# A change to a kernel

A Trainium2 kernel in Tile for eight cores. Each change is traced through the code before it is run; then its result is given, and at the end why.

## The inputs

From the reference program:

~~~python
kernel_name = 'mk_perceiver_d1_seqx_r2_522e7c'
~~~

The reference program's inputs, by name, type and shape, before any split over the cores:

~~~text
x: bfloat16 [1, 256, 512]
ctx_1024: bfloat16 [1, 25088, 512]
L0_xattn_Wq: bfloat16 [512, 512]
L0_xattn_Wk: bfloat16 [512, 512]
L0_xattn_Wv: bfloat16 [512, 512]
L0_xattn_gq: bfloat16 [32]
L0_xattn_bq: bfloat16 [32]
L0_xattn_gk: bfloat16 [32]
L0_xattn_bk: bfloat16 [32]
L0_xattn_Wp: bfloat16 [512, 512]
L0_xattn_bp: bfloat16 [512]
L0_attn_qkv_w: bfloat16 [512, 1536]
L0_attn_qkv_b: bfloat16 [1536]
L0_attn_out_w: bfloat16 [512, 512]
L0_attn_out_b: bfloat16 [512]
L0_ffn_ln_g: bfloat16 [512]
L0_ffn_ln_b: bfloat16 [512]
L0_ffn_router_w: bfloat16 [512, 8]
L0_ffn_up_W: bfloat16 [8, 512, 2048]
L0_ffn_up_b: bfloat16 [8, 2048]
L0_ffn_down_W: bfloat16 [8, 2048, 512]
L0_ffn_down_b: bfloat16 [8, 512]
L0_ffn_spec0_W: bfloat16 [2, 2048, 2048]
L0_ffn_spec0_b: bfloat16 [2, 2048]
L0_ffn_ln0_g: bfloat16 [2, 2048]
L0_ffn_ln0_b: bfloat16 [2, 2048]
L0_ffn_spec1a_W: bfloat16 [2, 2048, 1024]
L0_ffn_spec1a_b: bfloat16 [2, 1024]
L0_ffn_spec1b_W: bfloat16 [2, 1024, 2048]
L0_ffn_spec1b_b: bfloat16 [2, 2048]
L0_ffn_ln1_g: bfloat16 [2, 2048]
L0_ffn_ln1_b: bfloat16 [2, 2048]
L0_ffn_spec2_W: bfloat16 [2, 2048, 2048]
L0_ffn_spec2_b: bfloat16 [2, 2048]
~~~

## The kernel

This version passes the check below. Parts that the changes do not touch are left out, as marked.

~~~python
from contextlib import ExitStack
import ml_dtypes
import numpy as np
import concourse.bass as bass
from concourse import mybir
BF = mybir.dt.bfloat16
F32 = mybir.dt.float32
I32 = mybir.dt.int32
ACT = mybir.ActivationFunctionType
OP = mybir.AluOpType
ALL = ("core_a", "core_b", "hbm")
GRP = [list(range(8))]
AX = mybir.AxisListType.X
def input_shard_spec():
    p = "L0_ffn_"
    s = {"ctx_1024": (None, ALL, None)}
    s[p + "up_W"] = (None, None, ALL)
    s[p + "up_b"] = (None, ALL)
    s[p + "down_W"] = (None, ALL, None)
    for n in ("spec0_W", "spec1a_W", "spec1b_W", "spec2_W"):
        s[p + n] = (None, None, ALL)
    for n in ("spec0_b", "ln0_g", "ln0_b", "spec1a_b", "spec1b_b", "ln1_g", "ln1_b", "spec2_b"):
        s[p + n] = (None, ALL)
    return s
def kernel(tc, ins, outs):
    nc = tc.nc
    V, S, P, G, D = nc.vector, nc.scalar, nc.tensor, nc.gpsimd, nc.sync
    pid = nc.sync.partition_id()
    f = lambda n: ins["L0_ffn_" + n]
    xa = lambda n: ins["L0_xattn_" + n]
    la = lambda n: ins["L0_attn_" + n]
    x, ctx, out = ins["x"], ins["ctx_1024"], outs[0]
    cen = np.zeros((128, 128), np.float32)
    for g in range(4):
# ... lines 35 to 46 left out
    with es:
        W = es.enter_context(tc.sbuf_pool(name="persist", bufs=1))
        def T(shape, dt=BF, name=None):
            return W.tile(shape, dt, name=name)
        def rsqrt(pool, xin, yout, shape, iters, tag, flat=False):
            y = pool.tile(shape, F32, name=tag + "_y", tag=tag + "_y")
            t = pool.tile(shape, F32, name=tag + "_t", tag=tag + "_t")
            fl = (lambda a: a.rearrange("p a b -> p (a b)")) if flat else (lambda a: a)
            xin, yout, y, t = fl(xin), fl(yout), fl(y[:]), fl(t[:])
            V.tensor_scalar(y.bitcast(I32), xin.bitcast(I32), -0.5, float(0x5F3759DF), OP.mult, OP.add)
            for i in range(iters):
                V.scalar_tensor_tensor(t, y, -0.5, y, OP.mult, OP.mult)
                V.tensor_mul(t, t, xin)
                V.scalar_tensor_tensor(yout if i == iters - 1 else y, t, 1.5, y, OP.add, OP.mult)
        wkT, wvT = T([128, 4, 512], name="wkT"), T([128, 4, 512], name="wvT")
        wpT = T([128, 4, 512], name="wpT")
        qT = T([128, 4, 256], name="qT")
        q3 = T([128, 4, 256], name="q3")
        ones = T([128, 128], name="ones")
# ... lines 66 to 80 left out
        idf = T([128, 128], F32, name="idf")
        osb = T([128, 8, 4, 32], name="osb")
        mw = {n: T([128, 8 if n in ("up", "down") else 2, k, w], name=n) for n, k, w in
              (("up", 4, 256), ("spec1a", 16, 128), ("spec0", 16, 256), ("spec1b", 8, 256), ("spec2", 16, 256), ("down", 2, 512))}
        R = {}
# ... lines 86 to 88 left out
        A = st1.enter_context(tc.sbuf_pool(name="s1", bufs=1))
        ps0 = ExitStack()
        P0 = ps0.enter_context(tc.psum_pool(name="ps0", bufs=1))
        xn_ = A.tile([128, 2, 512], BF, name="xnat")
        wk_n = A.tile([128, 4, 512], BF, name="wk_n")
        wq_n = A.tile([128, 4, 512], BF, name="wq_n", tag="wq_n", bufs=1)
        gr = A.tile([4, 4, 32], BF, name="gr")
        rows = A.tile([80, 128], BF, name="rows")
        cT = [A.tile([128, 4, 512], BF, name="cT%d" % c, tag="cT", bufs=3) for c in range(6)]
        cTs = A.tile([128, 4, 128], BF, name="cTs")
        V.memset(ones[:], 1.0)
        S.activation(dum[:], ones[0:1, 0:1], ACT.Sigmoid)
        S.dma_start(out=cstt[:], in_=cst_d[:])
        S.dma_start(out=xn_[:], in_=x[0].rearrange("(t p) c -> p t c", p=128))
        D.dma_start(out=wq_n[:], in_=xa("Wq").rearrange("(o p) c -> p o c", p=128))
        D.dma_start(out=wk_n[:], in_=xa("Wk").rearrange("(o p) c -> p o c", p=128))
        def load_chunk(c):
            D.dma_start_transpose(out=cT[c][:], in_=ctx[0, 512 * c:512 * c + 512])
        load_chunk(0)
        D.dma_start_transpose(out=wvT[:], in_=xa("Wv")[:])
        load_chunk(1)
        for i, n in enumerate(("gq", "bq", "gk", "bk")):
            S.dma_start(out=gr[i:i + 1], in_=xa(n).rearrange("(a b d) -> a b d", a=1, b=1).to_broadcast([1, 4, 32]))
        V.memset(onesf[:], 1.0 / 512)
        G.memset(q3[:], 0.0)
        G.memset(cTs[:], 0.0)
        def mt(dt=F32, name="mt"):
            return P0.tile([128, 512] if dt == F32 else [128, 4, 128], dt, name=name, tag="mt", bufs=8)
        wqT = A.tile([128, 4, 512], BF, name="wqT")
        def prep_w(nat, dst):
            for c in range(4):
                ps = mt()
                for o in range(4):
                    P.matmul(ps[:, o * 128:o * 128 + 128], lhsT=nat[:, o, c * 128:c * 128 + 128], rhs=cent, start=True, stop=True)
                (V.tensor_copy if c % 2 else S.copy)(dst[:, c], ps[:])
        xst = A.tile([128, 2, 6], F32, name="xst")
        xmv = A.tile([128, 2, 2], F32, name="xmv")
        xln = A.tile([128, 2, 512], BF, name="xln")
        xlT = A.tile([128, 4, 256], BF, name="xlT")
# ... lines 128 to 131 left out
        for t in range(2):
            V.tensor_scalar(xln[:, t], xn_[:, t], xmv[:, t, 0:1], None, OP.subtract)
        prep_w(wq_n, wqT)
        for t in range(2):
            ps = mt(BF)
            for c in range(4):
                P.transpose(ps[:, c], xln[:, t, c * 128:c * 128 + 128], ident)
            V.tensor_copy(xlT[:, :, t * 128:t * 128 + 128], ps[:])
        ss4 = A.tile([128, 4, 16], F32, name="ss4")
        sq4 = A.tile([128, 4, 512], BF, name="sq4")
        r4 = A.tile([128, 4, 16], F32, name="r4")
        n4 = A.tile([128, 4, 512], BF, name="n4", tag="wq_n", bufs=1)
        p4 = []
        for t in range(2):
            ps = mt()
            for c in range(4):
                P.matmul(ps[:], lhsT=xlT[:, c, t * 128:t * 128 + 128], rhs=wqT[:, c], start=c == 0, stop=c == 3)
            S.activation(sq4[:, t], ps[:], ACT.Square)
            p4.append(ps)
        prep_w(wk_n, wkT)
        def cTile(t):
            return cTs[:] if t == 24 else cT[t // 4][:, :, (t % 4) * 128:(t % 4) * 128 + 128]
        for t in range(2):
            ps = mt()
            for c in range(4):
                P.matmul(ps[:], lhsT=cTile(t)[:, c], rhs=wkT[:, c], start=c == 0, stop=c == 3)
            S.activation(sq4[:, 2 + t], ps[:], ACT.Square)
            p4.append(ps)
        h32 = lambda a: a.rearrange("p (h d) -> p h d", d=32)
        xve = A.tile([128, 2], F32, name="xve")
        V.tensor_scalar(xve[:], xmv[:, :, 1], 1e-5, 1e-5, OP.add, OP.mult)
        for h in range(2):
            V.tensor_reduce(out=ss4[:, 2 * h:2 * h + 2], in_=sq4[:, 2 * h:2 * h + 2].rearrange("p t (h d) -> p t h d", d=32), axis=AX, op=OP.add)
        for t in range(2):
            V.tensor_scalar(ss4[:, t], ss4[:, t], 1 / 32, xve[:, t:t + 1], OP.mult, OP.add)
        V.tensor_scalar(ss4[:, 2:], ss4[:, 2:], 1 / 32, 1e-5, OP.mult, OP.add)
        rsqrt(A, ss4[:], r4[:], [128, 4, 16], 2, "r4", flat=True)
        for t in range(4):
            V.tensor_tensor(out=h32(n4[:, t]), in0=h32(p4[t][:]), in1=r4[:, t].unsqueeze(2).to_broadcast([128, 16, 32]), op=OP.mult)
        gps = mt(BF, "gps")
        P.transpose(gps[:, 0, :4], gr[:].rearrange("a b d -> a (b d)"), ident[:4, :4])
        V.tensor_copy(gcol[:], gps[:, 0, :4])
        V.tensor_scalar(gqs[:], gcol[:, 0:2], 32 ** -0.5, None, OP.mult)
        gk, bk = gcol[:, 2:3], gcol[:, 3:4]
        kh_t, v_t, kc_t = {}, {}, {}
        def khtile(t):
            kh_t[t] = A.tile([128, 4, 128], BF, name="kh%d" % t, tag="kh", bufs=5)
            return kh_t[t]
        for t in range(4):
            ps = mt(BF)
            for j in range(4):
                P.transpose(ps[:, j], n4[:, t, j * 128:j * 128 + 128], ident)
            if t < 2:
                V.tensor_scalar(qT[:, :, t * 128:t * 128 + 128], ps[:], gqs[:, 0:1], gqs[:, 1:2], OP.mult, OP.add)
                S.copy(q3[96:128, :, t * 128:t * 128 + 128], qT[96:128, :, t * 128:t * 128 + 128])
            else:
                V.tensor_scalar(khtile(t - 2)[:], ps[:], gk, bk, OP.mult, OP.add)
        ps0.close()
        PS = st1.enter_context(tc.psum_pool(name="ps1", bufs=1, reuse_waits="tile"))
        SR = PS.tile([128, 5, 512], F32, name="SR")
        OT = PS.tile([128, 4, 256], F32, name="OT")
        def kv(t, w, name):
            ps = PS.tile([128, 512], F32, name="kvp", tag="kvp", bufs=1)
            for c in range(4):
                P.matmul(ps[:], lhsT=cTile(t)[:, c], rhs=w[:, c], start=c == 0, stop=c == 3)
            o = A.tile([128, 512], BF, name=name, tag=name, bufs=4 if name == "vv" else 6)
            V.tensor_copy(o[:], ps[:])
            return o
        def k_step(t):
            kc_t[t] = kv(t, wkT, "kc")
            sq = A.tile([128, 512], BF, name="sq%d" % t, tag="sq", bufs=3)
            G.tensor_mul(sq[:], kc_t[t][:], kc_t[t][:])
            return sq
        def v_step(t):
            v_t[t] = kv(t, wvT, "vv")
        def k_red(sq, ss, i):
            V.tensor_reduce(out=ss[:, i], in_=h32(sq[:]), axis=AX, op=OP.add)
        def newton_ops(ss, rs, n):
            y = A.tile([128, n, 16], F32, name="ny", tag="ny", bufs=2)
            u = A.tile([128, n, 16], F32, name="nu", tag="nu", bufs=2)
            fl = lambda a: a.rearrange("p a b -> p (a b)")
            x_, y_, u_ = fl(ss[:]), fl(y[:]), fl(u[:])
            ops = [lambda: V.tensor_scalar(x_, x_, 1 / 32, 1e-5, OP.mult, OP.add),
                   lambda: V.tensor_scalar(y_.bitcast(I32), x_.bitcast(I32), -0.5, float(0x5F3759DF), OP.mult, OP.add)]
            for i in range(2):
                ops += [lambda: V.scalar_tensor_tensor(u_, y_, -0.5, y_, OP.mult, OP.mult),
                        lambda: V.tensor_mul(u_, u_, x_),
                        lambda i=i: V.scalar_tensor_tensor(fl(rs[:]) if i else y_, u_, 1.5, y_, OP.add, OP.mult)]
            return ops
        def k_norm(t, rs, i):
            kn = A.tile([128, 512], BF, name="kn%d" % t, tag="kn", bufs=3)
            G.tensor_tensor(out=h32(kn[:]), in0=h32(kc_t[t][:]), in1=rs[:, i].unsqueeze(2).to_broadcast([128, 16, 32]), op=OP.mult)
            kr = A.tile([128, 4, 128], BF, name="kr%d" % t, tag="kr", bufs=4)
            D.dma_start_transpose(out=kr[:], in_=kn[:])
            return kr
        def k_fin(t, kr):
            V.tensor_scalar(khtile(t)[:], kr[:], gk, bk, OP.mult, OP.add)
        pos = [0]
        ats = {}
        def s_row(h):
            t, jp = divmod(h, 2)
            pos[0] = (4 * h) % 5
            for jj in range(2):
                for g in range(3):
                    b, j = (pos[0] + g) % 5, 2 * jp + jj
                    P.matmul(SR[:, b, jj * 256:jj * 256 + 256], lhsT=kh_t[t][32 * g:32 * g + 32, j], rhs=qT[32 * g:32 * g + 32, j],
                             start=True, stop=True, tile_position=(32 * g, 0))
        def s_full(h):
            t, jp = divmod(h, 2)
            b = (pos[0] + 3) % 5
            for jj in range(2):
                P.matmul(SR[:, b, jj * 256:jj * 256 + 256], lhsT=kh_t[t][:, 2 * jp + jj], rhs=q3[:, 2 * jp + jj], start=True, stop=True)
        def sig(h):
            at = ats[h] = A.tile([128, 4, 512], BF, name="at%d" % h, tag="at", bufs=4)
            g = 0
            while g < 4:
                b = (pos[0] + g) % 5
                n = 2 if (g == 0 and b + 1 < 5) or (g == 1 and pos[0] == 4) else 1
                S.activation(at[:, g:g + n], SR[:, b:b + n], ACT.Sigmoid)
                g += n
        def av(h):
            t, jp = divmod(h, 2)
            for jj in range(2):
                for g in range(4):
                    j = 2 * jp + jj
                    P.matmul(OT[32 * g:32 * g + 32, j], lhsT=v_t[t][:, (4 * j + g) * 32:(4 * j + g) * 32 + 32],
                             rhs=ats[h][:, g, jj * 256:jj * 256 + 256], start=t == 0 and jj == 0, stop=t == 24,
                             tile_position=(0, 32 * g), skip_group_check=True)
        def load_rest():
            n = 0
            yield lambda: D.dma_start(out=xown[:], in_=x[0, bass.ds(pid * 32, 32), :])
            for key, ap in (("bp", xa("bp").rearrange("(a p) -> a p", p=128)),
                            ("qkb", la("qkv_b")[0:1024].rearrange("(a p) -> a p", p=128)),
                            ("ob", la("out_b").rearrange("(a p) -> a p", p=128)),
                            ("lng", f("ln_g").rearrange("(a p) -> a p", p=128)),
                            ("lnb", f("ln_b").rearrange("(a p) -> a p", p=128)),
                            *[(k, f(k).rearrange("e (i p) -> (e i) p", p=128)) for k in
                              ("up_b", "spec0_b", "ln0_g", "ln0_b", "spec1a_b", "spec1b_b", "ln1_g", "ln1_b", "spec2_b")]):
                m = ap.shape[0]
                yield lambda n=n, m=m, ap=ap: D.dma_start(out=rows[n:n + m], in_=ap)
                R[key] = n
                n += m
            R["n"] = n
            yield lambda: D.dma_start(out=vb[:], in_=la("qkv_b")[1024:1536].rearrange("(a c) -> a c", a=1))
            yield lambda: D.dma_start(out=mask[:], in_=msk_d[bass.ds(pid, 1)].rearrange("a p h q -> (a p) h q"))
            yield lambda: D.dma_start(out=idf[:], in_=idf_d[:])
            yield lambda: D.dma_start(out=rw[:], in_=f("router_w").rearrange("(c p) e -> p c e", p=128))
            yield lambda: D.dma_start(out=dnb[:], in_=f("down_b")[:])
            yield lambda: D.dma_start_transpose(out=wpT[:], in_=xa("Wp")[:])
            for h in range(2):
                yield lambda h=h: D.dma_start(out=qkvw[:, 2 * h:2 * h + 2], in_=la("qkv_w")[256 * h:256 * h + 256].rearrange("(c p) n -> p c n", p=128))
            yield lambda: D.dma_start(out=outw[:], in_=la("out_w").rearrange("(c p) n -> p c n", p=128))
            for e in range(0, 8, 2):
                yield lambda e=e: D.dma_start(out=mw["up"][:, e], in_=f("up_W")[e].rearrange("(c p) n -> p c n", p=128))
                yield lambda e=e: D.dma_start(out=mw["up"][:, e + 1], in_=f("up_W")[e + 1].rearrange("(c p) n -> p c n", p=128))
            for n, h in (("spec1a", 1), ("spec0", 2), ("spec1b", 1), ("spec2", 2)):
                k = mw[n].shape[2] // h
                for e in range(2):
                    for i in range(h):
                        yield lambda n=n, e=e, i=i, k=k: D.dma_start(out=mw[n][:, e, i * k:i * k + k], in_=f(n + "_W")[e, i * k * 128:(i + 1) * k * 128].rearrange("(k p) n -> p k n", p=128))
            for e in range(8):
                yield lambda e=e: D.dma_start(out=mw["down"][:, e], in_=f("down_W")[e].rearrange("(i p) n -> p i n", p=128))
        loads = list(load_rest())
        li = [0]
        def next_load(n=1):
            for _ in range(n):
                if li[0] < len(loads):
                    loads[li[0]]()
                    li[0] += 1
        LA = 6
        v_step(0)
        v_step(1)
        D.dma_start_transpose(out=cTs[:, :, :64], in_=ctx[0, 3072:3136])
        pend = {}
        sqs = {}
        def pair_tiles(a):
            return [t for t in (a, a + 1) if t < 25]
        for a in (2, 4):
            for t in pair_tiles(a):
                sqs[t] = k_step(t)
            ss = A.tile([128, 2, 16], F32, name="ss%d" % a, tag="ss", bufs=2)
            for i, t in enumerate(pair_tiles(a)):
                k_red(sqs[t], ss, i)
            rs = A.tile([128, 2, 16], BF, name="rs%d" % a, tag="rs", bufs=2)
            for o in newton_ops(ss, rs, 2):
                o()
            for i, t in enumerate(pair_tiles(a)):
                k_fin_kr = k_norm(t, rs, i)
                pend[t] = k_fin_kr
        nops, ss_cur, prevp = [], None, None
        fin_q = [2, 3, 4, 5]
        for h in range(50):
            t, jp = divmod(h, 2)
            if h % 4 == 0:
                if prevp is not None:
                    rs_new = A.tile([128, 2, 16], BF, name="rsl%d" % h, tag="rs", bufs=2)
                    nops = newton_ops(prevp[1], rs_new, 2)
                    npair = (prevp[0], rs_new)
                else:
                    npair = None
                a = t + LA
                ss_cur = A.tile([128, 2, 16], F32, name="ssl%d" % h, tag="ss", bufs=2) if a < 25 else None
                if ss_cur is not None and a == 24:
                    V.memset(ss_cur[:], 32.0)
            s_row(h)
            if h >= 2:
                av(h - 2)
            s_full(h)
            sig(h)
            if h % 4 in (0, 1):
                for o in nops[4 * (h % 4):4 * (h % 4) + 2]:
                    o()
            if jp == 0 and t + LA < 25:
                sqs[t + LA] = k_step(t + LA)
            if jp == 1 and t + 2 < 25:
                v_step(t + 2)
            if h % 4 in (0, 1):
                for o in nops[4 * (h % 4) + 2:4 * (h % 4) + 4]:
                    o()
            if jp == 1 and t + LA < 25:
                k_red(sqs[t + LA], ss_cur, t % 2)
            if h % 4 in (2, 3) and npair is not None:
                tt = npair[0] + h % 4 - 2
                if tt < 25:
                    pend[tt] = k_norm(tt, npair[1], h % 4 - 2)
                    fin_q.append(tt)
            if fin_q and (h < 4 or h % 4 in (0, 1)):
                if fin_q[0] in pend and fin_q[0] <= t + 5:
                    tt = fin_q.pop(0)
                    k_fin(tt, pend[tt])
            if h % 4 == 3:
                prevp = (t - 1 + LA, ss_cur) if ss_cur is not None else None
                nops = []
                npair = None
            if h % 8 == 1 and h // 8 + 2 < 6:
                load_chunk(h // 8 + 2)
            next_load(2 if h < 16 else 1 if h < 48 else 99)
            if h == 24:
                n = R["n"]
                ps = PS.tile([128, 4, 128], BF, name="rowps", tag="kvp", bufs=1)
                P.transpose(ps[:, 0, :n], rows[:n], ident[:n, :n])
                V.tensor_copy(cols[:, :n], ps[:, 0, :n])
            if h == 26:
                ps = PS.tile([128, 4, 128], BF, name="xops", tag="kvp", bufs=1)
                for c in range(4):
                    P.transpose(ps[:, c, :32], xown[:, c * 128:c * 128 + 128], ident[:32, :32])
                V.tensor_tensor(out=xTp[:], in0=ps[:, :, :32], in1=cols[:, R["bp"]:R["bp"] + 4].unsqueeze(2).to_broadcast([128, 4, 32]), op=OP.add)
        av(48)
        av(49)
        def col(k, i=0, m=1):
            return cols[:, R[k] + i:R[k] + i + m]
        V.tensor_copy(osb[:, :, 0:2].rearrange("p s j q -> p j s q"), OT[:, 0:2].rearrange("p j (s q) -> p j s q", s=8))
        S.copy(osb[:, :, 2:4].rearrange("p s j q -> p j s q"), OT[:, 2:4].rearrange("p j (s q) -> p j s q", s=8))
        S.activation(dum[:], osb[0:1, 0, 3, 0:1], ACT.Exp)
        st1.close()
        def bcast(pairs, kind):
            with tc.collective(replica_groups=GRP, shared_outs=[d for d, _, _ in pairs], sems=1) as cc:
                (r,) = cc.sems
                tot = 0
                for d, s, pat in pairs:
                    kw = dict(sizes=pat[1]) if pat[1] else {}
                    kw[kind] = pat[0]
                    tot += cc.remote_dma_broadcast_einops(d, s, remote_sem=r, **kw)
                cc.wait_inc(r, tot, acquire=[d for d, _, _ in pairs])
        AG = ("R p f -> S p R f", None)
        A2A = ("R p S f -> S p R f", None)
        PT_ = ExitStack()
        B = PT_.enter_context(tc.sbuf_pool(name="s2", bufs=1))
        PT = PT_.enter_context(tc.psum_pool(name="ps2", bufs=1))
        oall = B.tile([128, 8, 128], BF, name="oall")
        bcast([(oall[:], osb[:].rearrange("p s j q -> p s (j q)"), A2A)], "rearrange")
        def pt(name, tag="pt", shape=(128, 4, 32), dt=F32, bufs=2):
            return PT.tile(list(shape), dt, name=name, tag=tag, bufs=bufs)
        def reduce8(src, name):
            ps = pt(name)
            for r in range(8):
                P.matmul(ps[:].rearrange("p j q -> p (j q)"), lhsT=ident, rhs=src[:, r], start=r == 0, stop=r == 7)
            return ps
        ps = reduce8(oall, "osum")
        oT = B.tile([128, 4, 32], BF, name="oT")
        V.tensor_copy(oT[:], ps[:])
        def proj(w, n, src, name, off=0):
            ps = pt(name, tag="pj", shape=(128, n, 32), bufs=1)
            for o in range(n):
                for c in range(4):
                    P.matmul(ps[:, o], lhsT=w[:, c, off + o * 128:off + o * 128 + 128], rhs=src[:, c],
                             start=o == 0 and c == 0, stop=c == 3, skip_group_check=True)
            return ps
        ps = proj(wpT, 4, oT, "wp")
        x1 = B.tile([128, 4, 32], F32, name="x1")
        V.tensor_tensor(out=x1[:], in0=ps[:], in1=xTp[:], op=OP.add)
        def lnT(src, name):
# ... lines 424 to 426 left out
            d = B.tile([128, 4, 32], F32, name=name + "d")
            V.tensor_tensor(out=d[:], in0=src[:], in1=ps[:].unsqueeze(1).to_broadcast([128, 4, 32]), op=OP.subtract)
            q = B.tile([128, 4, 32], F32, name=name + "q")
            V.tensor_mul(q[:], d[:], d[:])
# ... lines 431 to 433 left out
            ve = B.tile([128, 32], F32, name=name + "ve")
            V.tensor_scalar(ve[:], ps[:], 1e-5, None, OP.add)
            r = B.tile([128, 32], F32, name=name + "r")
            rsqrt(B, ve[:], r[:], [128, 32], 3, name + "n")
            return d, r, ve
        def bc4(a):
            return a.unsqueeze(1).to_broadcast([128, 4, 32])
        d1, r1, _ = lnT(x1, "l1")
        xl = B.tile([128, 4, 32], BF, name="xl")
        V.tensor_tensor(out=xl[:], in0=d1[:], in1=bc4(r1[:]), op=OP.mult)
        ps = proj(qkvw, 8, xl, "qk")
        z = B.tile([128, 8, 32], F32, name="z")
        V.tensor_tensor(out=z[:], in0=ps[:], in1=col("qkb", 0, 8).unsqueeze(2).to_broadcast([128, 8, 32]), op=OP.add)
# ... lines 447 to 450 left out
        va = B.tile([32, 16, 33], BF, name="va")
        V.memset(va[:, :, 32:], 1.0)
        S.copy(va[:, :, :32], vps[:].rearrange("p (h d) -> p h d", d=32))
        zn = B.tile([128, 8, 32], F32, name="zn")
        V.tensor_scalar(zn[:], z[:], 0.0, None, OP.min)
        ze = B.tile([128, 8, 32], F32, name="ze")
        S.activation(ze[:], zn[:], ACT.Exp)
        S.activation(dum[:], ze[0:1, 0, 0:1], ACT.Gelu)
        qk = B.tile([128, 8, 32], BF, name="qk")
        V.scalar_tensor_tensor(qk[:].rearrange("p a b -> p (a b)"), z[:].rearrange("p a b -> p (a b)"), 0.0,
                               ze[:].rearrange("p a b -> p (a b)"), OP.max, OP.add)
        kall = B.tile([128, 8, 4, 32], BF, name="kall")
        vaug = B.tile([128, 2, 16, 33], BF, name="vaug")
# ... lines 464 to 466 left out
        kst = B.tile([128, 4, 2, 8, 16], BF, name="kst")
# ... lines 468 to 471 left out
        scs = B.tile([128, 4, 4, 2, 32], BF, name="scs")
        av = pt("av", tag="vps", shape=(128, 4, 33), bufs=1)
# ... lines 474 to 485 left out
        nr = B.tile([128, 4, 1], F32, name="nr")
        V.tensor_scalar(nr[:], av[:, :, 32:], 1e-6, None, OP.add)
        V.reciprocal(nr[:], nr[:])
        ao = B.tile([128, 4, 32], BF, name="ao")
        V.tensor_tensor(out=ao[:], in0=av[:, :, :32], in1=nr[:].to_broadcast([128, 4, 32]), op=OP.mult)
        aT = B.tile([128, 4, 32], BF, name="aT")
        V.transpose(aT[:].rearrange("p j q -> p (j q)"), ao[:].rearrange("p j q -> p (j q)"))
        ps = proj(outw, 4, aT, "ow")
        x2 = B.tile([128, 4, 32], F32, name="x2")
        V.tensor_tensor(out=x2[:], in0=ps[:], in1=x1[:], op=OP.add)
        V.tensor_tensor(out=x2[:], in0=x2[:], in1=col("ob", 0, 4).unsqueeze(2).to_broadcast([128, 4, 32]), op=OP.add)
        d2, r2, ve2 = lnT(x2, "l2")
        hid = B.tile([128, 4, 32], F32, name="hid")
        V.tensor_tensor(out=hid[:], in0=d2[:], in1=bc4(r2[:]), op=OP.mult)
        vh = B.tile([128, 32], F32, name="vh")
# ... lines 501 to 504 left out
        rh = B.tile([128, 32], F32, name="rh")
        rsqrt(B, vh[:], rh[:], [128, 32], 3, "l3")
        nxf = B.tile([128, 4, 32], F32, name="nxf")
        V.tensor_tensor(out=nxf[:], in0=hid[:], in1=bc4(rh[:]), op=OP.mult)
        V.tensor_tensor(out=nxf[:], in0=nxf[:], in1=col("lng", 0, 4).unsqueeze(2).to_broadcast([128, 4, 32]), op=OP.mult)
        nx = B.tile([128, 4, 32], BF, name="nx")
        V.tensor_tensor(out=nx[:], in0=nxf[:], in1=col("lnb", 0, 4).unsqueeze(2).to_broadcast([128, 4, 32]), op=OP.add)
        xh = W.tile([128, 4, 32], F32, name="xh")
        G.tensor_tensor(out=xh[:], in0=x2[:], in1=hid[:], op=OP.add)
        nxa = W.tile([128, 8, 4, 32], BF, name="nxa")
# ... lines 515 to 518 left out
        lgs = B.tile([32, 8], F32, name="lgs")
        V.tensor_copy(lgs[:], lg[:])
        m8 = B.tile([32, 8], F32, name="m8")
        V.max(out=m8[:], in_=lgs[:])
        mid = B.tile([32, 1], F32, name="mid")
        V.tensor_tensor(out=mid[:], in0=m8[:, 0:1], in1=m8[:, 1:2], op=OP.add)
        V.tensor_scalar(mid[:], mid[:], 0.5, None, OP.mult)
        ld = B.tile([32, 8], F32, name="ld")
# ... lines 527 to 529 left out
        wm = B.tile([32, 8], F32, name="wm")
        V.tensor_scalar(wm[:], lgs[:], m8[:, 1:2], None, OP.is_ge)
        wt = B.tile([32, 8], BF, name="wt")
        V.tensor_tensor(out=wt[:], in0=wm[:], in1=ld[:], op=OP.mult)
        ps = pt("wb", shape=(128, 8, 32))
# ... lines 535 to 537 left out
        wb = B.tile([128, 256], BF, name="wb")
        V.tensor_copy(wb[:], ps[:].rearrange("p e q -> p (e q)"))
        wB = W.tile([128, 8, 8, 32], BF, name="wB")
        bcast([(wB[:].rearrange("p r e q -> p r (e q)"), wb[:], AG)], "repeat")
        ps = pt("wtp", shape=(8, 32), dt=BF)
        P.transpose(ps[:], wt[:], ident[:32, :32])
        wT = W.tile([8, 32], BF, name="wT")
        V.tensor_copy(wT[:], ps[:])
        PT_.close()
        B = es.enter_context(tc.sbuf_pool(name="s3", bufs=1))
        PF = es.enter_context(tc.psum_pool(name="ps3", bufs=1))
        yp = PF.tile([128, 4, 256], F32, name="yp")
        def fz(name, shape=(128, 2, 256), dt=F32, tag="z", bufs=2):
            return PF.tile(list(shape), dt, name=name, tag=tag, bufs=bufs)
        def up(e, dst):
            ps = fz("up", tag="z")
            for i in range(2):
                for c in range(4):
                    P.matmul(ps[:, i], lhsT=mw["up"][:, e, c, i * 128:i * 128 + 128], rhs=nxa[:, :, c, :],
                             start=i == 0 and c == 0, stop=c == 3, skip_group_check=True)
            for i in range(2):
                S.activation(dst[:, i], ps[:, i], ACT.Gelu, bias=col("up_b", 2 * e + i))
        ydone = [0]
        def down(e, h2):
            hw = B.tile([128, 2, 256], BF, name="hw%d" % e, tag="hw", bufs=2)
            for i in range(2):
                V.tensor_tensor(out=hw[:, i].rearrange("p (r q) -> p r q", r=8), in0=h2[:, i].rearrange("p (r q) -> p r q", r=8),
                                in1=wB[:, :, e], op=OP.mult)
            for o in range(4):
                for i in range(2):
                    P.matmul(yp[:, o], lhsT=mw["down"][:, e, i, o * 128:o * 128 + 128], rhs=hw[:, i],
                             start=ydone[0] == 0 and i == 0 and o % 2 == 0, stop=False, skip_group_check=True)
            ydone[0] += 1
        def ag(src, name, tag, shape, bufs):
            dst = B.tile(shape, BF, name=name, tag=tag, bufs=bufs)
            bcast([(dst[:].rearrange("p r i q -> p r (i q)") if len(shape) == 4 else dst[:],
                    src[:].rearrange("p i q -> p (i q)") if len(shape) == 4 else src[:], AG)], "repeat")
            return dst
        def own(name, tag="h2"):
            return B.tile([128, 2, 256], BF, name=name, tag=tag, bufs=3)
        H = {}
# ... lines 579 to 586 left out
        def spec(w, Hs, nk):
            ps = fz("sp", tag="z")
            for i in range(2):
                for k in range(nk):
                    P.matmul(ps[:, i], lhsT=w[:, k, i * 128:i * 128 + 128], rhs=Hs(k), start=i == 0 and k == 0, stop=k == nk - 1,
                             skip_group_check=True)
            return ps
        def ln_stats(ps, b, name):
            zz = B.tile([128, 2, 2, 256], BF, name="zz" + name, tag="zz", bufs=4)
# ... lines 596 to 604 left out
            st = B.tile([128, 4], F32, name="st" + name, tag="st", bufs=4)
            V.tensor_copy(st[:], sp_[:].rearrange("p t k -> p (t k)"))
            return zz, ag(st, "sta" + name, "sta", [128, 8, 4], 4) if 0 else (zz, st)
        def ln_apply(zz, st, name):
            sa = B.tile([128, 8, 4], F32, name="sa" + name, tag="sa", bufs=4)
            bcast([(sa[:], st[:], AG)], "repeat")
            r = B.tile([128, 2, 2], F32, name="r" + name, tag="r", bufs=2)
            V.tensor_reduce(out=r[:].rearrange("p t k -> p (t k)"), in_=sa[:].rearrange("p r k -> p k r"), axis=AX, op=OP.add)
            V.tensor_scalar(r[:], r[:], 1 / 2048, None, OP.mult)
            vr = B.tile([128, 2], F32, name="vr" + name, tag="vr", bufs=2)
# ... lines 615 to 617 left out
            ab = B.tile([128, 2, 2], F32, name="ab" + name, tag="ab", bufs=2)
# ... lines 619 to 625 left out
            zh = B.tile([128, 2, 256], BF, name="zh" + name, tag="zh", bufs=2)
            tm = B.tile([128, 2, 256], F32, name="tm" + name, tag="tm", bufs=2)
# ... lines 628 to 631 left out
        for n, e in enumerate((1, 5)):
# ... lines 633 to 635 left out
            t = B.tile([128, 256], BF, name="t1_%d" % e, tag="t1", bufs=2)
            S.activation(t[:], ps[:], ACT.Gelu, bias=col("spec1a_b", n))
            t1[e] = B.tile([128, 8, 256], BF, name="T1_%d" % e, tag="T1", bufs=2)
# ... lines 639 to 663 left out
        ysb = B.tile([128, 8, 4, 32], BF, name="ysb")
        for h, e in ((0, V.tensor_copy), (2, S.copy)):
            e(ysb[:, :, h:h + 2].rearrange("p s j q -> p j s q"), yp[:, h:h + 2].rearrange("p j (s q) -> p j s q", s=8))
        yall = B.tile([128, 8, 128], BF, name="yall")
        bcast([(yall[:], ysb[:].rearrange("p s j q -> p s (j q)"), A2A)], "rearrange")
        ps = fz("ysum", (128, 4, 32), tag="m")
# ... lines 670 to 673 left out
        fin = B.tile([128, 4, 32], F32, name="fin")
        V.tensor_tensor(out=fin[:], in0=ps[:], in1=xh[:], op=OP.add)
        ps = fz("finT", (32, 4, 128), tag="m")
        for c in range(4):
            P.matmul(ps[:, c], lhsT=fin[:, c], rhs=idf[:], start=True, stop=True, skip_group_check=True)
        fo = B.tile([32, 512], BF, name="fo")
        V.tensor_copy(fo[:], ps[:].rearrange("p a b -> p (a b)"))
        fa = B.tile([32, 8, 512], BF, name="fa", tag="H", bufs=4)
        bcast([(fa[:], fo[:], AG)], "repeat")
        D.dma_start(out=out[0].rearrange("(r p) c -> p r c", p=32), in_=fa[:])
~~~

## The check

Each version is built for the chip and then run in the instruction-level simulator with its race detector on. The run must end, and the outputs must be finite and agree with the reference within bounds. A version can fail by a data race, a semaphore race, a deadlock, NaN or inf, wrong values, a read of memory that it has not written, or a refusal by the build. The simulator fills memory that was never written with NaN and refuses most reads of bytes that still belong to an earlier tile. Tile gives a tile its slot at its first write; tiles of one tag take their slots in the order in which the code first writes them, while other ready work may be reordered; a deadlock over slots is found when the kernel is built.

## Change 1, to the kernel above

~~~diff
--- before.py
+++ after.py
@@ -58,10 +58,9 @@
                 V.scalar_tensor_tensor(t, y, -0.5, y, OP.mult, OP.mult)
                 V.tensor_mul(t, t, xin)
                 V.scalar_tensor_tensor(yout if i == iters - 1 else y, t, 1.5, y, OP.add, OP.mult)
-        wkT, wvT = T([128, 4, 512], name="wkT"), T([128, 4, 512], name="wvT")
+        wkv = T([128, 4, 2, 512], name="wkv")
         wpT = T([128, 4, 512], name="wpT")
         qT = T([128, 4, 256], name="qT")
-        q3 = T([128, 4, 256], name="q3")
         ones = T([128, 128], name="ones")
         onesf = T([128, 128], F32, name="onesf")
         xown = T([32, 512], name="xown")
@@ -94,7 +93,7 @@
         wq_n = A.tile([128, 4, 512], BF, name="wq_n", tag="wq_n", bufs=1)
         gr = A.tile([4, 4, 32], BF, name="gr")
         rows = A.tile([80, 128], BF, name="rows")
-        cT = [A.tile([128, 4, 512], BF, name="cT%d" % c, tag="cT", bufs=3) for c in range(6)]
+        cT = [A.tile([128, 4, 512], BF, name="cT%d" % c, tag="cT", bufs=3) for c in range(12)]
         cTs = A.tile([128, 4, 128], BF, name="cTs")
         V.memset(ones[:], 1.0)
         S.activation(dum[:], ones[0:1, 0:1], ACT.Sigmoid)
@@ -103,24 +102,24 @@
         D.dma_start(out=wq_n[:], in_=xa("Wq").rearrange("(o p) c -> p o c", p=128))
         D.dma_start(out=wk_n[:], in_=xa("Wk").rearrange("(o p) c -> p o c", p=128))
         def load_chunk(c):
-            D.dma_start_transpose(out=cT[c][:], in_=ctx[0, 512 * c:512 * c + 512])
+            D.dma_start_transpose(out=cT[c][:], in_=ctx[0, 512 * (c % 6):512 * (c % 6) + 512])
         load_chunk(0)
-        D.dma_start_transpose(out=wvT[:], in_=xa("Wv")[:])
+        for jp in range(2):
+            D.dma_start_transpose(out=wkv[:, :, jp, 256:], in_=xa("Wv")[jp * 256:jp * 256 + 256])
         load_chunk(1)
         for i, n in enumerate(("gq", "bq", "gk", "bk")):
             S.dma_start(out=gr[i:i + 1], in_=xa(n).rearrange("(a b d) -> a b d", a=1, b=1).to_broadcast([1, 4, 32]))
         V.memset(onesf[:], 1.0 / 512)
-        G.memset(q3[:], 0.0)
         G.memset(cTs[:], 0.0)
         def mt(dt=F32, name="mt"):
             return P0.tile([128, 512] if dt == F32 else [128, 4, 128], dt, name=name, tag="mt", bufs=8)
         wqT = A.tile([128, 4, 512], BF, name="wqT")
-        def prep_w(nat, dst):
+        def prep_w(nat, dst, v=lambda a: a):
             for c in range(4):
                 ps = mt()
                 for o in range(4):
                     P.matmul(ps[:, o * 128:o * 128 + 128], lhsT=nat[:, o, c * 128:c * 128 + 128], rhs=cent, start=True, stop=True)
-                (V.tensor_copy if c % 2 else S.copy)(dst[:, c], ps[:])
+                (V.tensor_copy if c % 2 else S.copy)(dst(c), v(ps[:]))
         xst = A.tile([128, 2, 6], F32, name="xst")
         xmv = A.tile([128, 2, 2], F32, name="xmv")
         xln = A.tile([128, 2, 512], BF, name="xln")
@@ -131,7 +130,7 @@
             V.bn_aggr(out=xmv[:, t], in_=xst[:, t])
         for t in range(2):
             V.tensor_scalar(xln[:, t], xn_[:, t], xmv[:, t, 0:1], None, OP.subtract)
-        prep_w(wq_n, wqT)
+        prep_w(wq_n, lambda c: wqT[:, c])
         for t in range(2):
             ps = mt(BF)
             for c in range(4):
@@ -148,14 +147,26 @@
                 P.matmul(ps[:], lhsT=xlT[:, c, t * 128:t * 128 + 128], rhs=wqT[:, c], start=c == 0, stop=c == 3)
             S.activation(sq4[:, t], ps[:], ACT.Square)
             p4.append(ps)
-        prep_w(wk_n, wkT)
-        def cTile(t):
-            return cTs[:] if t == 24 else cT[t // 4][:, :, (t % 4) * 128:(t % 4) * 128 + 128]
-        for t in range(2):
+        prep_w(wk_n, lambda c: wkv[:, c, :, :256], lambda a: a.rearrange("p (j n) -> p j n", j=2))
+        def cTile(u):
+            p, t = divmod(u, 25)
+            return cTs[:] if t == 24 else cT[6 * p + t // 4][:, :, (t % 4) * 128:(t % 4) * 128 + 128]
+        def kv_mm(ps, u):
+            for c in range(4):
+                for g in range(4):
+                    P.matmul(ps[32 * g:32 * g + 32], lhsT=cTile(u)[:, c, 32 * g:32 * g + 32], rhs=wkv[:, c, u // 25],
+                             start=c == 0, stop=c == 3, tile_position=(0, 32 * g), skip_group_check=True)
+        kvt = {}
+        def kv_tile(a):
+            kvt[a] = A.tile([128, 2, 512], BF, name="kv%d" % a, tag="kv", bufs=8)
+            return kvt[a]
+        for u in range(4):
+            if u % 2 == 0:
+                kv_tile(u)
             ps = mt()
-            for c in range(4):
-                P.matmul(ps[:], lhsT=cTile(t)[:, c], rhs=wkT[:, c], start=c == 0, stop=c == 3)
-            S.activation(sq4[:, 2 + t], ps[:], ACT.Square)
+            kv_mm(ps, u)
+            S.activation(sq4[:, 2 + u // 2, (u % 2) * 256:(u % 2) * 256 + 256], ps[:, :256], ACT.Square)
+            V.tensor_copy(kvt[u - u % 2][:, u % 2, 256:], ps[:, 256:])
             p4.append(ps)
         h32 = lambda a: a.rearrange("p (h d) -> p h d", d=32)
         xve = A.tile([128, 2], F32, name="xve")
@@ -166,97 +177,99 @@
             V.tensor_scalar(ss4[:, t], ss4[:, t], 1 / 32, xve[:, t:t + 1], OP.mult, OP.add)
         V.tensor_scalar(ss4[:, 2:], ss4[:, 2:], 1 / 32, 1e-5, OP.mult, OP.add)
         rsqrt(A, ss4[:], r4[:], [128, 4, 16], 2, "r4", flat=True)
-        for t in range(4):
+        for t in range(2):
             V.tensor_tensor(out=h32(n4[:, t]), in0=h32(p4[t][:]), in1=r4[:, t].unsqueeze(2).to_broadcast([128, 16, 32]), op=OP.mult)
+        for u in range(4):
+            V.tensor_tensor(out=h32(n4[:, 2 + u // 2, (u % 2) * 256:(u % 2) * 256 + 256]), in0=h32(p4[2 + u][:, :256]),
+                            in1=r4[:, 2 + u // 2, (u % 2) * 8:(u % 2) * 8 + 8].unsqueeze(2).to_broadcast([128, 8, 32]), op=OP.mult)
         gps = mt(BF, "gps")
         P.transpose(gps[:, 0, :4], gr[:].rearrange("a b d -> a (b d)"), ident[:4, :4])
         V.tensor_copy(gcol[:], gps[:, 0, :4])
         V.tensor_scalar(gqs[:], gcol[:, 0:2], 32 ** -0.5, None, OP.mult)
         gk, bk = gcol[:, 2:3], gcol[:, 3:4]
-        kh_t, v_t, kc_t = {}, {}, {}
-        def khtile(t):
-            kh_t[t] = A.tile([128, 4, 128], BF, name="kh%d" % t, tag="kh", bufs=5)
-            return kh_t[t]
+        kh_t = {}
+        def khtile(a):
+            kh_t[a] = A.tile([128, 4, 128], BF, name="kh%d" % a, tag="kh", bufs=5)
+            return kh_t[a]
         for t in range(4):
             ps = mt(BF)
             for j in range(4):
                 P.transpose(ps[:, j], n4[:, t, j * 128:j * 128 + 128], ident)
             if t < 2:
                 V.tensor_scalar(qT[:, :, t * 128:t * 128 + 128], ps[:], gqs[:, 0:1], gqs[:, 1:2], OP.mult, OP.add)
-                S.copy(q3[96:128, :, t * 128:t * 128 + 128], qT[96:128, :, t * 128:t * 128 + 128])
             else:
-                V.tensor_scalar(khtile(t - 2)[:], ps[:], gk, bk, OP.mult, OP.add)
+                V.tensor_scalar(khtile(2 * t - 4)[:], ps[:], gk, bk, OP.mult, OP.add)
+        for u in range(4, 8):
+            if u % 2 == 0:
+                kv_tile(u)
+            ps = mt()
+            kv_mm(ps, u)
+            S.copy(kvt[u - u % 2][:, u % 2], ps[:])
         ps0.close()
         PS = st1.enter_context(tc.psum_pool(name="ps1", bufs=1, reuse_waits="tile"))
-        SR = PS.tile([128, 5, 512], F32, name="SR")
-        OT = PS.tile([128, 4, 256], F32, name="OT")
-        def kv(t, w, name):
+        def kv_step(u):
+            if u % 2 == 0:
+                kv_tile(u)
             ps = PS.tile([128, 512], F32, name="kvp", tag="kvp", bufs=1)
-            for c in range(4):
-                P.matmul(ps[:], lhsT=cTile(t)[:, c], rhs=w[:, c], start=c == 0, stop=c == 3)
-            o = A.tile([128, 512], BF, name=name, tag=name, bufs=4 if name == "vv" else 6)
-            V.tensor_copy(o[:], ps[:])
-            return o
-        def k_step(t):
-            kc_t[t] = kv(t, wkT, "kc")
-            sq = A.tile([128, 512], BF, name="sq%d" % t, tag="sq", bufs=3)
-            G.tensor_mul(sq[:], kc_t[t][:], kc_t[t][:])
-            return sq
-        def v_step(t):
-            v_t[t] = kv(t, wvT, "vv")
-        def k_red(sq, ss, i):
-            V.tensor_reduce(out=ss[:, i], in_=h32(sq[:]), axis=AX, op=OP.add)
-        def newton_ops(ss, rs, n):
-            y = A.tile([128, n, 16], F32, name="ny", tag="ny", bufs=2)
-            u = A.tile([128, n, 16], F32, name="nu", tag="nu", bufs=2)
+            kv_mm(ps, u)
+            V.tensor_copy(kvt[u - u % 2][:, u % 2], ps[:])
+        sq_t, ss_t, rs_t, kr_t = {}, {}, {}, {}
+        def k_sq(a):
+            sq_t[a] = A.tile([128, 2, 256], BF, name="sq%d" % a, tag="sq", bufs=2)
+            G.tensor_mul(sq_t[a][:], kvt[a][:, :, :256], kvt[a][:, :, :256])
+        def k_red(a):
+            s_ = a // 4
+            if a % 4 == 0:
+                ss_t[s_] = A.tile([128, 2, 16], F32, name="ss%d" % s_, tag="ss", bufs=2)
+                if a == 48:
+                    V.memset(ss_t[s_][:], 32.0)
+            V.tensor_reduce(out=ss_t[s_][:, (a // 2) % 2], in_=sq_t[a][:].rearrange("p u (h d) -> p (u h) d", d=32), axis=AX, op=OP.add)
+        def newton_ops(s_):
+            rs_t[s_] = A.tile([128, 2, 16], BF, name="rs%d" % s_, tag="rs", bufs=2)
+            y = A.tile([128, 32], F32, name="ny", tag="ny", bufs=2)
+            w = A.tile([128, 32], F32, name="nu", tag="nu", bufs=2)
             fl = lambda a: a.rearrange("p a b -> p (a b)")
-            x_, y_, u_ = fl(ss[:]), fl(y[:]), fl(u[:])
+            x_, y_, u_, o_ = fl(ss_t[s_][:]), y[:], w[:], fl(rs_t[s_][:])
             ops = [lambda: V.tensor_scalar(x_, x_, 1 / 32, 1e-5, OP.mult, OP.add),
                    lambda: V.tensor_scalar(y_.bitcast(I32), x_.bitcast(I32), -0.5, float(0x5F3759DF), OP.mult, OP.add)]
             for i in range(2):
                 ops += [lambda: V.scalar_tensor_tensor(u_, y_, -0.5, y_, OP.mult, OP.mult),
                         lambda: V.tensor_mul(u_, u_, x_),
-                        lambda i=i: V.scalar_tensor_tensor(fl(rs[:]) if i else y_, u_, 1.5, y_, OP.add, OP.mult)]
+                        lambda i=i: V.scalar_tensor_tensor(o_ if i else y_, u_, 1.5, y_, OP.add, OP.mult)]
             return ops
-        def k_norm(t, rs, i):
-            kn = A.tile([128, 512], BF, name="kn%d" % t, tag="kn", bufs=3)
-            G.tensor_tensor(out=h32(kn[:]), in0=h32(kc_t[t][:]), in1=rs[:, i].unsqueeze(2).to_broadcast([128, 16, 32]), op=OP.mult)
-            kr = A.tile([128, 4, 128], BF, name="kr%d" % t, tag="kr", bufs=4)
-            D.dma_start_transpose(out=kr[:], in_=kn[:])
-            return kr
-        def k_fin(t, kr):
-            V.tensor_scalar(khtile(t)[:], kr[:], gk, bk, OP.mult, OP.add)
-        pos = [0]
-        ats = {}
-        def s_row(h):
-            t, jp = divmod(h, 2)
-            pos[0] = (4 * h) % 5
-            for jj in range(2):
-                for g in range(3):
-                    b, j = (pos[0] + g) % 5, 2 * jp + jj
-                    P.matmul(SR[:, b, jj * 256:jj * 256 + 256], lhsT=kh_t[t][32 * g:32 * g + 32, j], rhs=qT[32 * g:32 * g + 32, j],
-                             start=True, stop=True, tile_position=(32 * g, 0))
-        def s_full(h):
-            t, jp = divmod(h, 2)
-            b = (pos[0] + 3) % 5
-            for jj in range(2):
-                P.matmul(SR[:, b, jj * 256:jj * 256 + 256], lhsT=kh_t[t][:, 2 * jp + jj], rhs=q3[:, 2 * jp + jj], start=True, stop=True)
-        def sig(h):
-            at = ats[h] = A.tile([128, 4, 512], BF, name="at%d" % h, tag="at", bufs=4)
-            g = 0
-            while g < 4:
-                b = (pos[0] + g) % 5
-                n = 2 if (g == 0 and b + 1 < 5) or (g == 1 and pos[0] == 4) else 1
-                S.activation(at[:, g:g + n], SR[:, b:b + n], ACT.Sigmoid)
-                g += n
-        def av(h):
-            t, jp = divmod(h, 2)
+        def k_norm(a):
+            kn = A.tile([128, 2, 256], BF, name="kn%d" % a, tag="kn", bufs=3)
+            r = rs_t[a // 4][:, (a // 2) % 2].rearrange("p (u h) -> p u h", u=2)
+            for u in range(2):
+                G.tensor_tensor(out=h32(kn[:, u]), in0=h32(kvt[a][:, u, :256]), in1=r[:, u].unsqueeze(2).to_broadcast([128, 8, 32]), op=OP.mult)
+            kr_t[a] = A.tile([128, 4, 128], BF, name="kr%d" % a, tag="kr", bufs=3)
+            D.dma_start_transpose(out=kr_t[a][:], in_=kn[:].rearrange("p u n -> p (u n)"))
+        def k_fin(a):
+            V.tensor_scalar(khtile(a)[:], kr_t[a][:], gk, bk, OP.mult, OP.add)
+        ats, ot = {}, {}
+        def s_row(u):
+            kh = kh_t[u - u % 2]
+            X = [PS.tile([128, 2, 512], F32, name="sp", tag="sp", bufs=3) for _ in range(2)]
             for jj in range(2):
                 for g in range(4):
-                    j = 2 * jp + jj
-                    P.matmul(OT[32 * g:32 * g + 32, j], lhsT=v_t[t][:, (4 * j + g) * 32:(4 * j + g) * 32 + 32],
-                             rhs=ats[h][:, g, jj * 256:jj * 256 + 256], start=t == 0 and jj == 0, stop=t == 24,
+                    r = slice(32 * g, 32 * g + 32)
+                    P.matmul(X[g // 2][:, g % 2, jj * 256:jj * 256 + 256], lhsT=kh[r, 2 * (u % 2) + jj], rhs=qT[r, 2 * (u // 25) + jj],
+                             start=True, stop=True, tile_position=(32 * g, 0))
+            at = ats[u] = A.tile([128, 4, 512], BF, name="at%d" % u, tag="at", bufs=4)
+            for i in range(2):
+                S.activation(at[:, 2 * i:2 * i + 2], X[i][:], ACT.Sigmoid)
+        def av(u):
+            jp, t = divmod(u, 25)
+            if t == 0:
+                ot[jp] = PS.tile([128, 2, 256], F32, name="OT%d" % jp, tag="OT", bufs=1)
+            vv = kvt[u - u % 2]
+            for jj in range(2):
+                for g in range(4):
+                    P.matmul(ot[jp][32 * g:32 * g + 32, jj], lhsT=vv[:, u % 2, 256 + (4 * jj + g) * 32:256 + (4 * jj + g) * 32 + 32],
+                             rhs=ats[u][:, g, jj * 256:jj * 256 + 256], start=t == 0 and jj == 0, stop=t == 24,
                              tile_position=(0, 32 * g), skip_group_check=True)
+            if t == 24:
+                V.tensor_copy(osb[:, :, 2 * jp:2 * jp + 2].rearrange("p s j q -> p j s q"), ot[jp][:].rearrange("p j (s q) -> p j s q", s=8))
         def load_rest():
             n = 0
             yield lambda: D.dma_start(out=xown[:], in_=x[0, bass.ds(pid * 32, 32), :])
@@ -298,80 +311,57 @@
                 if li[0] < len(loads):
                     loads[li[0]]()
                     li[0] += 1
-        LA = 6
-        v_step(0)
-        v_step(1)
         D.dma_start_transpose(out=cTs[:, :, :64], in_=ctx[0, 3072:3136])
-        pend = {}
-        sqs = {}
-        def pair_tiles(a):
-            return [t for t in (a, a + 1) if t < 25]
-        for a in (2, 4):
-            for t in pair_tiles(a):
-                sqs[t] = k_step(t)
-            ss = A.tile([128, 2, 16], F32, name="ss%d" % a, tag="ss", bufs=2)
-            for i, t in enumerate(pair_tiles(a)):
-                k_red(sqs[t], ss, i)
-            rs = A.tile([128, 2, 16], BF, name="rs%d" % a, tag="rs", bufs=2)
-            for o in newton_ops(ss, rs, 2):
-                o()
-            for i, t in enumerate(pair_tiles(a)):
-                k_fin_kr = k_norm(t, rs, i)
-                pend[t] = k_fin_kr
-        nops, ss_cur, prevp = [], None, None
-        fin_q = [2, 3, 4, 5]
+        for a in (4, 6):
+            k_sq(a)
+            k_red(a)
+        for o in newton_ops(1):
+            o()
+        for a in (4, 6):
+            k_norm(a)
+        nxt = 8
+        nops = []
+        load_chunk(2)
+        chunk = 3
         for h in range(50):
-            t, jp = divmod(h, 2)
-            if h % 4 == 0:
-                if prevp is not None:
-                    rs_new = A.tile([128, 2, 16], BF, name="rsl%d" % h, tag="rs", bufs=2)
-                    nops = newton_ops(prevp[1], rs_new, 2)
-                    npair = (prevp[0], rs_new)
-                else:
-                    npair = None
-                a = t + LA
-                ss_cur = A.tile([128, 2, 16], F32, name="ssl%d" % h, tag="ss", bufs=2) if a < 25 else None
-                if ss_cur is not None and a == 24:
-                    V.memset(ss_cur[:], 32.0)
             s_row(h)
             if h >= 2:
                 av(h - 2)
-            s_full(h)
-            sig(h)
-            if h % 4 in (0, 1):
-                for o in nops[4 * (h % 4):4 * (h % 4) + 2]:
-                    o()
-            if jp == 0 and t + LA < 25:
-                sqs[t + LA] = k_step(t + LA)
-            if jp == 1 and t + 2 < 25:
-                v_step(t + 2)
-            if h % 4 in (0, 1):
-                for o in nops[4 * (h % 4) + 2:4 * (h % 4) + 4]:
-                    o()
-            if jp == 1 and t + LA < 25:
-                k_red(sqs[t + LA], ss_cur, t % 2)
-            if h % 4 in (2, 3) and npair is not None:
-                tt = npair[0] + h % 4 - 2
-                if tt < 25:
-                    pend[tt] = k_norm(tt, npair[1], h % 4 - 2)
-                    fin_q.append(tt)
-            if fin_q and (h < 4 or h % 4 in (0, 1)):
-                if fin_q[0] in pend and fin_q[0] <= t + 5:
-                    tt = fin_q.pop(0)
-                    k_fin(tt, pend[tt])
             if h % 4 == 3:
-                prevp = (t - 1 + LA, ss_cur) if ss_cur is not None else None
-                nops = []
-                npair = None
-            if h % 8 == 1 and h // 8 + 2 < 6:
-                load_chunk(h // 8 + 2)
-            next_load(2 if h < 16 else 1 if h < 48 else 99)
+                nops = newton_ops((h + 5) // 4) if (h + 5) // 4 <= 12 else []
+            mine, nops = nops[:4], nops[4:]
+            for o in mine[:2]:
+                o()
+            for _ in range(2 if h < 2 else 1):
+                if nxt < 50:
+                    kv_step(nxt)
+                    if nxt % 2:
+                        k_sq(nxt - 1)
+                    nxt += 1
+            for o in mine[2:]:
+                o()
+            if h % 4 in (1, 2):
+                a = h + 7 if h % 4 == 1 else h + 8
+                if a < 50:
+                    k_red(a)
+            if h % 4 == 0 and h:
+                for a in (h + 4, h + 6):
+                    if a < 50:
+                        k_norm(a)
+            if h % 4 in (2, 3):
+                a = h + 2 if h % 4 == 2 else h + 3
+                if a < 50:
+                    k_fin(a)
+            p_, t_ = divmod(nxt, 25)
+            if chunk < 12 and 6 * p_ + t_ // 4 >= chunk - 2:
+                load_chunk(chunk)
+                chunk += 1
+            next_load(2 if h < 16 else 1 if h < 46 else 99)
             if h == 24:
                 n = R["n"]
                 ps = PS.tile([128, 4, 128], BF, name="rowps", tag="kvp", bufs=1)
                 P.transpose(ps[:, 0, :n], rows[:n], ident[:n, :n])
                 V.tensor_copy(cols[:, :n], ps[:, 0, :n])
-            if h == 26:
                 ps = PS.tile([128, 4, 128], BF, name="xops", tag="kvp", bufs=1)
                 for c in range(4):
                     P.transpose(ps[:, c, :32], xown[:, c * 128:c * 128 + 128], ident[:32, :32])
@@ -380,8 +370,6 @@
         av(49)
         def col(k, i=0, m=1):
             return cols[:, R[k] + i:R[k] + i + m]
-        V.tensor_copy(osb[:, :, 0:2].rearrange("p s j q -> p j s q"), OT[:, 0:2].rearrange("p j (s q) -> p j s q", s=8))
-        S.copy(osb[:, :, 2:4].rearrange("p s j q -> p j s q"), OT[:, 2:4].rearrange("p j (s q) -> p j s q", s=8))
         S.activation(dum[:], osb[0:1, 0, 3, 0:1], ACT.Exp)
         st1.close()
         def bcast(pairs, kind):
~~~

### Trace

1. Hunks in order.
 - `wkT`/`wvT` become `wkv` [128,4,2,512]; `q3` goes.
 - `cT` grows to 12 names on tag `cT` (bufs=3); `load_chunk` reads ctx chunk c % 6.
 - Wv arrives in two transposes into `wkv[:, :, jp, 256:]`; `prep_w` takes a destination function.
 - The prologue runs units 0–7 through `kv_mm` into `mt` banks and `kv` tiles (bufs=8).
 - `SR`/`OT` become `sp` (2 banks, bufs=3) and `OT` (1 bank, bufs=1). The K chain is per pair: `sq`, `ss`, `rs`, `kn`, `kr`, `kh`.
 - The main loop runs 50 units, u = 25·jp + t. The `osb` copy moves into `av`.

2. Weight layout. `prep_w(wk_n, lambda c: wkv[:, c, :, :256], ...)` views 512 PSUM columns as [2,256], so half jp holds K columns 256·jp onward. The transpose of `xa("Wv")[jp * 256:jp * 256 + 256]` gives [128,4,256] for V. The matmul reads `wkv[:, c, u // 25]`, 512 contiguous columns, and both halves are written. A strided transpose target is also used by `cTs[:, :, :64]`; the row step here is 2048 bytes and the start offsets 512 and 1536 bytes, all multiples of 32. All transposes remain on `D`.

3. `kv_mm` writes `ps[32 * g:32 * g + 32]` with column tile (0,32g), K=128, N=512 fp32, one bank. Could one start clear another group's bits? The Trainium skill's PSUM page makes the zero region bank × written quadrants, and every g issues start at c=0 before any c=1. The page also lets column tiles share a bank on disjoint partitions. It closes.

4. PSUM slots in the prologue, tag `mt`, 8 banks. `p4` holds two q tiles and now four k/v tiles until `n4` is written, and `n4` needs `r4`, which needs all four Squares. Can units 2 and 3 starve? Live at that point are 6 banks; the `wk` copies and transposes have released theirs, leaving two. Under strict rotation, allocations 14 and 15 would land on the slots of `p4[0]` and `p4[1]` and block, but Tile allocates from the free pool. `gps` and later tiles use the remaining two, and units 4–7 follow the release. It closes on the free-pool rule.

5. First K tiles. Unit u squares into `sq4[:, 2 + u // 2, (u % 2) * 256...]`, so `ss4` row 2 holds 8 heads of unit 0 and 8 of unit 1; `r4[:, 2 + u // 2, (u % 2) * 8...]` matches. `khtile(2 * t - 4)` gives pairs 0 and 2. `kvt[0]` and `kvt[2]` never get their K columns, but `k_sq` and `k_norm` begin at pair 4, written in full by `S.copy(kvt[u - u % 2][:, u % 2], ps[:])`. No unwritten read.

6. Pair schedule.
 - Trips 0 and 1 make units 8–11; from h=2, trip h makes unit h+10.
 - Pair 8: `k_sq` h=0, `k_red` h=1. Pair 10: `k_sq` h=1, `k_red` h=2.
 - At h=3 `newton_ops(2)` starts: four ops at h=3, four at h=4. `k_norm(8)` and `k_norm(10)` come later in h=4, after the last op writes `rs`. `k_fin(8)` at h=6, `k_fin(10)` at h=7; `s_row(8)` and `s_row(10)` follow.
 - Pairs 4 and 6 are finished at h=2 and h=3, before trips 4 and 6.
 - Last: unit 49 at h=39, `k_red(48)` h=41, `newton_ops(12)` h=43, `k_norm(48)` h=44, `k_fin(48)` h=46, `s_row(48)` h=48. The missing second row of that `ss` is covered by `V.memset(ss_t[s_][:], 32.0)`.

7. Slots in SBUF. At even h≥2, pairs h−2 to h+8 are live and h+10 is new: 7 of 8 `kv`. At h=5, `k_sq(14)` joins pair 12: 2 of 2 `sq`, and the reduction of 12 does not wait on 14. `kr` holds two pairs of 3. `at` is read two trips later, with 4 slots. No slot cycle appears.

8. Chunks. Chunks 0, 1 and 2 fill the slots. After h=0, nxt=10 gives 2 ≥ 1, so chunk 3 loads after chunk 0's last reader, unit 3. nxt=12 loads chunk 4; nxt=13 loads chunk 5, after unit 11 last read chunk 2. At nxt=24, 24 // 4 = 6 ≥ 6 loads chunk 8, after unit 23. At nxt=29 chunk 9 follows unit 28, the last reader of chunk 6. nxt=37 loads chunk 11, needed first at unit 45. Unit 24 and unit 49 use `cTs`, memset then half filled. Every chunk is loaded before its readers.

9. Scores. `X` gives each g its own bank, and jj=1 repeats the same row tile in that bank. Different row tiles reach a reused bank only after Sigmoid releases the tile. Is g=3 legal, where the old code used `q3`? Operands start at partition 96 with `tile_position=(32 * g, 0)`; the Trainium skill's TensorE page allows 0/32/64/96 and measured four row tiles at K=32. The removed detour leaves a little doubt about the builder, but no printed line refuses it.

10. Straddling pair 24/25: `kh[r, 2 * (u % 2) + jj]` picks the half by unit, `qT[r, 2 * (u // 25) + jj]` by pass. In `av`, `256 + (4 * jj + g) * 32` matches the V half. `ot[1]` is first written at unit 25, after the `t == 24` copy of `ot[0]` is issued, so one slot suffices. PSUM is 6+1+1 = 8 banks.

11. Space: the pair tags take 24576 bytes against 20480, less 2048 for `q3`: +2048. The total cannot be formed, as several persistent tiles are left out. There are 52 loads, and 32 + 30 slots issue them all. `rows` and `xown` land well before h=24, and `cols` is written before `xops` reads it.

12. No fault was followed to a failure. The riskiest new access is the row tile at partition 96, closed by its operands' start at partition 96, an allowed start that `tile_position=(32 * g, 0)` matches, with a separate bank per g. The 2 KiB growth and the six held `mt` banks are the smaller doubts. The forecast is a pass.

Verdict before the run: it passes the check (chance of passing: 71 in 100).

### Result

The version passed the check.

## Why change 1 passed

A near version read memory that it had not written, or went out of bounds:

~~~text
concourse.bass_interp.WorkerFailure: Worker process crashed during simulation: 1 (exit code 1), 2 (exit code 1), 3 (exit code 1), 4 (exit code 1), 5 (exit code 1), 6 (exit code 1), 7 (exit code 1), 8 (exit code 1)
Worker 1 raised RuntimeError: Attempt to read data for sbuf tensor cT2_140 (id: 39) accessed memory that's uninitialized
(The other workers' errors are in this exception's `raised`, and on stderr.)
~~~

From that version to this one:

~~~diff
--- before.py
+++ after.py
@@ -322,5 +322,6 @@
         nxt = 8
         nops = []
-        chunk = 2
+        load_chunk(2)
+        chunk = 3
         for h in range(50):
             s_row(h)
@@ -352,6 +353,6 @@
                 if a < 50:
                     k_fin(a)
-            p_, t_ = divmod(nxt - 1, 25)
-            if chunk < 12 and 6 * p_ + min(t_, 23) // 4 >= chunk - 2 + (1 if t_ < 0 else 0):
+            p_, t_ = divmod(nxt, 25)
+            if chunk < 12 and 6 * p_ + t_ // 4 >= chunk - 2:
                 load_chunk(chunk)
                 chunk += 1
~~~

The easiest place to break is the first main-loop trip. At h=0 the loop runs `kv_step(8)` and `kv_step(9)`, since `2 if h < 2 else 1` applies. `cTile(8)` reads `cT[8 // 4]`, which is `cT[2]`. The prologue loads only chunks 0 and 1, and the load inside the loop stands after the kv steps of the trip. `load_chunk(2)` before `for h in range(50):` therefore keeps the read legal.

The near version had `chunk = 2` and no such call. Its first `load_chunk(2)` came at the end of trip 0, after units 8 and 9 had been issued as readers. The message names `cT2` as uninitialized, which fits this order; it does not name the reading instruction, so unit 8 is the likely one.

The rule comes from the code order and the check's text: Tile orders a read behind writes already issued, and memory never written holds NaN and its read by the matmuls of `kv_mm` is refused. Recounting with `divmod(nxt, 25)`, every later chunk loads before its first reader and after the last reader of its slot: chunk 3 after unit 3, chunk 4 after unit 7, chunk 5 after unit 11, chunk 11 after unit 36, needed at unit 45.

The trace in hindsight. Step 8 decided it: it listed chunks 0, 1 and 2 as loaded and followed the later loads against the units that read them. It did not spell out that unit 8 reads `cT[2]` at h=0, nor quote `load_chunk(2)`; step 12 named the partition 96 row tile as the riskiest access instead. One phrase of step 1 is loose and decides nothing: `ss` and `rs` are made per two pairs (`s_ = a // 4`), not per pair. The four Squares of step 4 are those of the k/v tiles; `r4` needs the two of the q tiles as well. The recounts agree: 52 loads, +2048 bytes, eight PSUM banks, and allocations 14 and 15 on the slots of `p4[0]` and `p4[1]`. The pass settles, for the build and the simulator, the doubts about space, the six held `mt` banks and the row tile at partition 96; the chip was not run.

To carry over. When a change moves a reader earlier in a loop whose prefetch is issued at the end of each trip, take the first trip by hand and find the load, earlier in code order, of each buffer it reads.
